# A change to a kernel

A Trainium2 kernel in raw Bass. Each change is traced through the code before it is run; then its result is given, and at the end why.

## The inputs

From the reference program:

~~~python
kernel_name = 'mk_adaln_d1_jaxref_r8_c929d4'
~~~

The reference program's inputs, by name, type and shape:

~~~text
L0_attn_x: float32 [16, 256, 128]
L0_attn_ln1_w: float32 [128]
L0_attn_Wq: float32 [128, 128]
L0_attn_Wk: float32 [128, 128]
L0_attn_Wv: float32 [128, 128]
L0_attn_rel_bias: float32 [32, 16]
L0_attn_scale: float32 [16]
L0_attn_Wo: float32 [128, 128]
L0_attn_ln2_w: float32 [128]
L0_attn_W1: float32 [128, 512]
L0_attn_W2: float32 [512, 128]
L0_ffn_gate_w: float32 [32, 128]
L0_ffn_w1: float32 [32, 128, 96]
L0_ffn_w3: float32 [32, 128, 96]
L0_ffn_w2: float32 [32, 96, 128]
L0_ffn_e_bias: float32 [32]
L0_c: float32 [16, 128]
L0_wmod: float32 [128, 768]
~~~

## The kernel

This version passes the check below. Parts that the changes do not touch are left out, as marked.

~~~python
from contextlib import ExitStack
import math
import numpy as np
import concourse.bass as bass
from concourse import mybir
ALU = mybir.AluOpType
ACT = mybir.ActivationFunctionType
F32 = mybir.dt.float32
BF16 = mybir.dt.bfloat16
I32 = mybir.dt.int32
U32 = mybir.dt.uint32
AX_X = mybir.AxisListType.X
RMAX = bass.bass_isa.ReduceOp.max
P = 128
NB, SEQ, D = 16, 256, 128
TPB = SEQ // P
NT = NB * TPB
H, HD = 16, 8
HID = 512
NBUCKET, MAXDIST = 32, 128
NE, TOPK, INNER = 32, 4, 96
LN_EPS, RMS_EPS, KQ_EPS = 1e-5, 1e-6, 1e-6
MASKED = -1e30
SAFE = -1.0
RL = 3 * P
UNITS = H // 2
HW = SEQ + P
UW = 2 * HW
QH = 4
DW = 144
YROWS = NT * P * TOPK
PARTS = 2
FIRST_PART = 12
NV = PARTS * NE
REGION = max(FIRST_PART, NB - FIRST_PART) * SEQ + P
DUMMY = NV * REGION
XTILES = NT * TOPK + NV
XG = 4
SLOTS = 64
LIVES = YROWS // (SLOTS * P)
YGROUP = 4
PGROUPS = FIRST_PART * TPB * TOPK // YGROUP
XSTEPS = XTILES // XG
GROUP = 4
BUFS = 8
PTILES = [FIRST_PART * TPB * TOPK + NE, (NB - FIRST_PART) * TPB * TOPK + NE]
NPAIR = NB // 2
S_A, S_B = 0, 2
PRE, CTX = 4, 6
def bucket_one_hot():
    out = np.zeros((NBUCKET, RL), np.float32)
    exact = NBUCKET // 2
    for d in range(1, SEQ):
        if d < exact:
            n = d
        else:
            big = np.log(np.float32(d) / np.float32(exact)) / np.float32(np.log(MAXDIST / exact))
            n = min(exact + int(np.float32(big * np.float32(NBUCKET - exact))), NBUCKET - 1)
        out[n, d + P - 1] = 1.0
    return out
def build(nc, x, ln1_w, Wq, Wk, Wv, rel_bias, scale, Wo, ln2_w, W1, W2, gate_w, w1, w3, w2, e_bias, c, wmod,
          onehot, out):
    ctx = ExitStack()
    with ctx:
        def sb(name, shape, dt=F32):
            return ctx.enter_context(nc.sbuf_tensor(name, shape, dt))
        def sem(name):
            return ctx.enter_context(nc.semaphore(name))
        def dram(name, shape):
            return nc.dram_tensor(name, shape, F32, kind="Internal").ap()
# ... lines 71 to 75 left out
        table = nc.dram_tensor("table", (PARTS, 4, P), I32, kind="Internal").ap()
        ident = sb("ident", [P, P])
        identb = sb("identb", [P, P], BF16)
        tri = sb("tri", [P, P], BF16)
# ... lines 80 to 106 left out
        X = sb("X", [P, NT, D])
        YQ = sb("YQ", [P, NT * D + GROUP * TPB * TOPK * DW])
        Y = YQ[:, 0:NT * D].rearrange("p (n d) -> p n d", d=D)
        BIAS = sb("BIAS", [P, UNITS, UW])
# ... lines 111 to 119 left out
        XH = sb("XH", [P, TPB, D])
        early = sb("early", [P, 2 * SEQ + UW])
        hT = [early[:, i * SEQ:(i + 1) * SEQ] for i in range(2)]
        HB = [sb(f"HB{i}", [P, TPB, D]) for i in range(2)]
        ssq = [sb(f"ssq{i}", [P, TPB]) for i in range(2)]
        hsq = sb("hsq", [P, TPB, D])
        QKN = sb("QKN", [P, 2 * TPB * P])
        QKR = sb("QKR", [P, 2 * TPB * P])
        sq = QKR
        RAW = [sb(f"RAW{i}", [P, TPB, 3 * D]) for i in range(2)]
        head_of = sb("head_of", [P, H])
        hmask = sb("hmask", [P, QH])
        QKT = YQ[:, NT * D:]
        QM = [QKT[:, i * (QH + 1) * SEQ:i * (QH + 1) * SEQ + QH * SEQ].rearrange("p (j t) -> p j t", j=QH)
              for i in range(2)]
        KT = [QKT[:, i * (QH + 1) * SEQ + QH * SEQ:(i + 1) * (QH + 1) * SEQ] for i in range(2)]
        VW = H // 4 * 32 + 16
        V = [sb(f"V{i}", [P, TPB, H // 4, VW]) for i in range(2)]
        v_flat = [V[i][:, :, :, :].rearrange("p t g x -> p t (g x)") for i in range(2)]
        NARG = 2 * TPB * H + TPB
# ... lines 140 to 144 left out
        L = [sb(f"L{i}", [P, UW]) for i in range(2)]
        LM = early[:, 2 * SEQ:]
        PR = [sb(f"PR{i}", [P, UW]) for i in range(4)]
        YT = sb("YT", [P, H // 8, SEQ])
        rden = sb("rden", [P, TPB, H])
        yss = sb("yss", [P, NT])
        YN = sb("YN", [P, TPB, D])
        YNT = sb("YNT", [P, SEQ])
# ... lines 153 to 161 left out
        ROWN = TPB * TOPK * DW
        h2_flat = [f[:, i * ROWN:(i + 1) * ROWN] for f, n in ((QKT, 4), (moda_flat, 3), (early, 1)) for i in range(n)]
        ROWS = [f.rearrange("p (t k w) -> p t k w", t=TPB, k=TOPK) for f in h2_flat]
        H2T = [YNT[:, :], YN[:, :, :].rearrange("p t d -> p (t d)")]
        H2E = [m[:, :, :].rearrange("p t d -> p (t d)") for m in (HB[1], hsq)]
        def h2t(b, n):
            return H2E[b] if at(b, 0, 1) else H2T[n % 2]
        XN = [QKN[:, i * SEQ:(i + 1) * SEQ].rearrange("p (t d) -> p t d", t=TPB) for i in range(2)]
# ... lines 170 to 175 left out
        OH = [sb(f"OH{i}", [P, TPB, TOPK, NE], BF16) for i in range(2)]
        OHT = sb("OHT", [P, TPB, TOPK, NE])
# ... lines 178 to 211 left out
        sg = [L[i][:, 0:XG * INNER] for i in range(2)]
        aa = [QKN[:, 0:XG * INNER], QKR[:, 0:XG * INNER]]
        aT = [hid[1][:, 0:2, :].rearrange("p a b -> p (a b)"), YT[:, :, :].rearrange("p a b -> p (a b)")]
        yidx = sb("yidx", [P, SLOTS + YGROUP], I32)
        tag = [sb(f"tag{i}", [P, XG, 2]) for i in range(4)]
        G = [f[:, i * TPB * TOPK * D:(i + 1) * TPB * TOPK * D].rearrange("p (t k d) -> p t k d", t=TPB, k=TOPK)
             for f, n in ((moda_flat, 4), (gates[0].rearrange("p b d -> p (b d)"), 2), (early, 1), (hid_flat[0], 1),
                          (w13, 6), (w2r[:, :, :].rearrange("p e d -> p (e d)"), 2)) for i in range(n)]
        EARLY = 8
        acc = [v_flat[0].rearrange("p t x -> p (t x)")[:, i * SEQ:(i + 1) * SEQ].rearrange(
            "p (t d) -> p t d", t=TPB) for i in range(4)]
        STEPS_M, STEPS_R, STEPS_G = 4, 11, 15
        def summed_on_pe(b):
            return b % 3 != 2
        PS = ctx.enter_context(nc.psum_tensor("PS", [P, 8, 512], F32))
        names = """ld_c ld_wm ident_ready ld_x0 ld_x ld_w ld_wo ld_v ld_b ld_e pool_c pool_s pool_n
# ... lines 228 to 230 left out
            ys_ready yr_ready pool_y xh_ready h_scaled h_ready h_kept xt_done hT_ready qkv_done raw_done sq_done ss_ready rs_done v_ready
            qn_done qkt_done
            qkt_act qkt_dve qk_done l_ready g_max g_in g_dve exp_done pv_done yt_ready o2_done o3_done o4_done
            ynt_ready o5_done y_ready
            c_s m_t m_tev m_hid relu_act w1_scaled m_z z_done
# ... lines 236 to 242 left out
        def at(b, *batches):
            return isinstance(b, int) and b in batches
        def bank(b, n=512, m=0):
            return PS[:, b, m:m + n]
        def pair_of(b, n):
            return [(b, n), (b + 1, n + 1)]
        ROW_BANKS = (0, 4)
        pairs = [pair_of(2 * k, 2 * (k % 2)) for k in range(NPAIR)]
        def scattered(n, batches=NB):
            return 16 * TPB * TOPK * len([b for b in range(batches) if b % BUFS == n])
        def part_of(b):
            return 0 if b < FIRST_PART else 1
        def all_turns(eng, turn, entered=False):
            def pair(k):
                return pairs[k] if 0 <= k < NPAIR else []
            def one(k):
                turn(pair(k), pair(k - 1), pair(k - 2) if k > 2 else [], pair(k + 1), k)
            for k in range(3 if entered else 2, NPAIR + 2):
                one(k)
        def z_bank(b, n, t):
            return bank(CTX + 1, P, SEQ + t * P) if at(b, 0, 1) else bank(3 + 4 * (n % 2), P, t * P)
        def settle(eng):
            eng.sem_inc(s["settled"], 1)
        class Steps:
            def __init__(self, eng, name, start=0, alone=False):
                self.eng, self.sem, self.n, self.at, self.alone = eng, s[name], start, 0, alone
            def __call__(self, ins):
                ins.then_inc(self.sem, 1)
                self.n += 1
                return ins
            def wait(self):
                self.eng.wait_ge(self.sem, self.at + self.n)
                if self.alone:
                    settle(self.eng)
# ... lines 277 to 293 left out
        def mean_var(dve, step, r, mean=mean, var=var, tmp=rstd, st1=st1, st2=st2):
            step.wait()
            step(dve.tensor_tensor(st1[:, r], stats[:, r, 1], stats[:, r, 4], ALU.add))
            step(dve.tensor_tensor(st2[:, r], stats[:, r, 1], stats[:, r, 4], ALU.subtract))
            step(dve.tensor_tensor(tmp[:, r], stats[:, r, 2], stats[:, r, 5], ALU.add))
            step.wait()
            step(dve.tensor_scalar(mean[:, r], st1[:, r], 0.5, None, ALU.mult))
            step(dve.scalar_tensor_tensor(st2[:, r], st2[:, r], 0.25, st2[:, r], ALU.mult, ALU.mult))
            step.wait()
            step(dve.scalar_tensor_tensor(var[:, r], tmp[:, r], 1.0 / D, st2[:, r], ALU.mult, ALU.add))
        def load_many(engine, table, at, top, n=8):
            return nc.values_load_multi_w_load_instructions(
                table[:, bass.ds(at, n)], engines=[engine], min_val=0, max_val=top,
                skip_runtime_bounds_check_because="every entry is clamped where the table is made")[1]
        def row_stats(dve, step, src):
            for n in range(NT):
                last = dve.bn_stats(stats[:, n, :], src[:, n, :])
            step(last)
        def tok(buf, b, t=0, n=1):
            return buf[:, bass.ds(b * TPB + t, n), :]
        def tok1(buf, b, t):
            return tok(buf, b, t).rearrange("p a d -> p (a d)")
        @block.sync
        def _(sp):
# ... lines 318 to 332 left out
            def rows_of_mod(first, n):
                return bass.AP(mod_rows.tensor, first * 6 * D, [[0, P], [6 * D, n], [1, 2 * D]])
            sp.dma_start(moda[:, 0:4, :, :].rearrange("p b m d -> p b (m d)"), rows_of_mod(0, 4)).then_inc(s["ld_moda0"], 16)
            sp.wait_ge(s["wr_dist"], 16)
            def replicate(j):
                sp.dma_start(dist_rep[j::QH, :, :].rearrange("h p l -> p h l"),
                             bass.AP(dist_row.tensor, j * RL, [[0, P], [QH * RL, QH], [1, RL]])
                             ).then_inc(s[f"rep_dist{j}"], 16)
            def skew(j):
                sp.wait_ge(s[f"rep_dist{j}"], 16)
                heads = BIAS[:, 2 * j:2 * j + 2, :].rearrange("p u (i w) -> p (u i) w", w=HW)
                for first, w in ((0, SEQ), (SEQ, P)):
                    src = bass.AP(dist_rep.tensor, j * P * RL + P, [[RL - 1, P], [QH * P * RL, QH], [1, w]])
                    sp.dma_start(heads[:, :, first:first + w], src).then_inc(s[f"ld_bias{j}"], 16)
# ... lines 347 to 365 left out
            sp.dma_start(bass.AP(xs.tensor, (REGION - P) * DW, [[DW, P], [REGION * DW, NV], [1, DW]]),
                         pad_row[:, :].unsqueeze(1).to_broadcast([P, NV, DW])).then_inc(s["zero_done"], 16)
            sp.dma_start(xs[DUMMY:DUMMY + P, :], pad_row[:, :]).then_inc(s["zero_done"], 16)
            sp.wait_ge(s["md_pe"], 1)
# ... lines 370 to 378 left out
            def zero_behind(first):
                for row in load_many(mybir.EngineType.SP, pads, first, DUMMY):
                    sp.dma_start(xs[bass.ds(row, P), :], pad_row[:, :]).then_inc(s["pad_done"], 16)
            def table_out(part):
                sp.wait_ge(s["t_ready"], part + 1)
                sp.dma_start(table[part].rearrange("j p -> p j"), tv[:, part, :], allow_slow_non_contiguous=True).then_inc(s["wr_t"], 16)
            def table_in(part):
                sp.wait_ge(s["wr_t"], 16 * (part + 1))
                n = 3 if part else 4
                sp.dma_start(treg[0:1, part:part + 2 * n - 1:2, :], table[part:part + 1, 0:n, :]).then_inc(s["ld_t"], 16)
                if part:
                    g = slice(PGROUPS, SLOTS * LIVES // YGROUP)
                    sp.dma_start(treg[0:1, 6, g], table[part:part + 1, 3, g]).then_inc(s["ld_t"], 16)
# ... lines 392 to 399 left out
            def rows_at(i):
                return load_many(mybir.EngineType.SP, rows_of, i * XG, DUMMY)
            def load_pair(rows, buf):
                for j in range(2 * XG):
                    sp.dma_start(xg[buf + j // XG][:, j % XG, :],
                                 xs[bass.ds(rows[j], P), :]).then_inc(s[f"x_rows{buf + j // XG}"], 16)
# ... lines 406 to 411 left out
            def load_four(i):
                for pair in range(2):
                    rows = rows_at(i + 2 * pair + 4)
                    sp.wait_ge(s["xt_ev"], i + 2 * pair + 2 + 2)
                    load_pair(rows, 2 * pair)
# ... lines 417 to 442 left out
        def _(pool):
# ... lines 444 to 482 left out
            STEPS_N = 13
            Y_STEPS, STATS_STEPS = 14, 20
            def scale_h(b, par):
                pool.wait_ge(s["xh_ready"], b + 1)
                settle(pool)
                pool.tensor_tensor(HB[par][:, :, :], XH[:, :, :], moda[:, bass.ds(b, 1), 1, :].to_broadcast([P, TPB, D]),
                                   ALU.mult).then_inc(s["h_scaled"], 1)
            def shift_h(b, par):
                pool.wait_ge(s["h_scaled"], b + 1)
                settle(pool)
                pool.tensor_tensor(HB[par][:, :, :], HB[par][:, :, :],
                                   moda[:, bass.ds(b, 1), 0, :].to_broadcast([P, TPB, D]), ALU.add).then_inc(s["h_ready"], 1)
            def keep_h(b, par):
                pool.wait_ge(s["h_ready"], b + 1)
                settle(pool)
                pool.tensor_copy(tok(Y, b, 0, TPB), HB[par][:, :, :]).then_inc(s["h_kept"], 1)
            def h_rows(b, par):
                if b >= 2:
                    pool.wait_ge(s["hT_ready"], b - 1)
                    settle(pool)
                scale_h(b, par)
                shift_h(b, par)
                keep_h(b, par)
            def squares(b, par):
                pool.wait_ge(s["raw_done"], b + 1)
                settle(pool)
                qk = RAW[par][:, :, 0:2 * D].rearrange("p t (q d) -> p t q d", q=2)
                pool.tensor_tensor(sq[:, :].rearrange("p (q t d) -> p t q d", q=2, t=TPB), qk, qk,
                                   ALU.mult).then_inc(s["sq_done"], 1)
            def norms(b, hb=None, par=None):
# ... lines 513 to 518 left out
                step(pool.tensor_tensor(arg[:, 0:nqk].rearrange("p (q t h) -> p q t h", q=2, t=TPB),
                                        nt1[:, 0:nqk].rearrange("p (q t h) -> p q t h", q=2, t=TPB),
                                        em[:, :].unsqueeze(1).unsqueeze(3).to_broadcast([P, 2, TPB, H]), ALU.add))
                step.wait()
                step(pool.tensor_scalar(rs[:, :].bitcast(I32), arg[:, :].bitcast(I32), -0.5, float(0x5f3759df),
# ... lines 524 to 545 left out
            def values(b, par):
                pool.wait_ge(s["rs_done"], b + 1)
                if not at(b, 0):
                    pool.wait_ge(s["pv_done"], (b - 1) * 4 + 2)
                settle(pool)
                for t in range(TPB):
                    last = pool.tensor_scalar(V[par][:, t, :, 0:4 * 32].rearrange("p g (c s) -> p c g s", s=32)[:, :, :, 0:HD],
                                              RAW[par][:, t, 2 * D:3 * D].rearrange("p (c g d) -> p c g d", c=QH, g=QH),
                                              rs[:, nqk + t:nqk + t + 1], None, ALU.mult)
                last.then_inc(s["v_ready"], 1)
            def row_max(b, units, guarded):
                for u in units if guarded else ():
                    pool.wait_ge(s["g_in"], b * UNITS + u + 1)
                    settle(pool)
                    pool.partition_all_reduce(LM[:, :], L[u % 2][:, :], P, RMAX).then_inc(s["g_max"], 1)
# ... lines 561 to 653 left out
            def attention(guarded):
                sequence(0, 0, guarded)
                with pool.Fori(0, 5) as two:
                    b = two * 2 + 1
                    sequence(b, 1, guarded)
                    sequence(b + 1, 0, guarded)
                for left in range(4, -1, -1):
                    sequence(NB - 1 - left, left % 2 ^ 1, guarded, left)
# ... lines 662 to 665 left out
            def scatter(g):
                for j in range(BUFS):
                    b = g * BUFS + j
                    pool.wait_ge(s["pos_ready"], b + 1)
                    pool.wait_ge(s["h2_copies"], b + 1)
                    settle(pool)
                    for t in range(TPB):
                        for k in range(TOPK):
                            pool.indirect_dma_start(
                                out=xs, out_offset=bass.IndirectOffsetOnAxis(
                                    ap=posi[j][:, t * TOPK + k:t * TOPK + k + 1], axis=0),
                                in_=ROWS[j][:, t, k, :], in_offset=None).then_inc(s[f"scat{j}"], 16)
# ... lines 678 to 689 left out
                        for j in range(YGROUP):
                            n = (half * groups + q) * YGROUP + j
                            pool.indirect_dma_start(
                                out=ys, out_offset=bass.IndirectOffsetOnAxis(ap=yidx[:, n:n + 1], axis=0),
                                in_=YQ[:, n * D:(n + 1) * D], in_offset=None).then_inc(s[f"yst{n // 16}"], 16)
            pool.wait_ge(s["ld_t"], 16)
            passes_of = treg[0:1, 6, :]
            for life in range(LIVES):
                y_rows(life)
        @block.scalar
        def _(act):
            xv = x.rearrange("b (t p) d -> p (b t) d", p=P)
            act.dma_start(X[:, 0:8, :], xv[:, 0:8, :]).then_inc(s["ld_x0"], 16)
            act.sem_inc(s["exp_done"], 2)
            act.wait_ge(s["ld_c"], 16)
            act.activation(cth[:, :], csb[:, :], ACT.Tanh, scale=0.5).then_inc(s["sc_act"], 1)
            for i in range(1, 4):
                act.dma_start(X[:, i * 8:(i + 1) * 8, :], xv[:, i * 8:(i + 1) * 8, :]).then_inc(s["ld_x"], 16)
            def make_hT(b, par):
                act.wait_ge(s["xt_done"], b + 1)
                if not at(b, 0, 1):
                    act.wait_ge(s["qkv_done"], b - 1)
                act.activation(hT[par][:, :], bank(CTX, SEQ), ACT.Copy)
                for t in range(TPB):
                    last = act.activation(hsq[:, t, :], HB[par][:, t, :], ACT.Square, accum_out=ssq[par][:, t:t + 1])
                last.then_inc(s["hT_ready"], 1)
            def raw(b, par):
                act.wait_ge(s["qkv_done"], b + 1)
                act.activation(RAW[par][:, :, :], PS[:, PRE:PRE + TPB, 0:3 * D], ACT.Copy).then_inc(s["raw_done"], 1)
            def qk_heads(b, par):
                act.wait_ge(s["qkt_done"], 2 * b + 1)
                act.activation(KT[par], bank(PRE, SEQ, SEQ), ACT.Copy)
                for j in range(2):
                    last = act.activation(QM[par][:, j, 0:SEQ - 1], bank(PRE, SEQ - 1, 1), ACT.Identity,
                                          scale=hmask[:, j:j + 1])
                last.then_inc(s["qkt_act"], 1)
            def exp(b, u):
                act.wait_ge(s["l_ready"], b * UNITS + u + 1 + 2)
                if u % 2 == 0:
                    act.wait_ge(s["pv_done"], b * 4 + u // 2 + 1)
                act.activation(PR[u % 4][:, :], L[u % 2][:, :], ACT.Exp).then_inc(s["exp_done"], 1)
            def context(b, half):
                act.wait_ge(s["pv_done"], b * 4 + 2 * half + 2 + 2)
                if half == 0 and not at(b, 0):
                    act.wait_ge(s["o2_done"], b)
                v = bank(CTX + half, SEQ)
                act.activation(YT[:, half, 1:SEQ], v[:, 0:SEQ - 1], ACT.Copy)
                act.activation(YT[:, half, 0:1], v[:, SEQ - 1:SEQ], ACT.Copy).then_inc(s["yt_ready"], 1)
            def yn_T(b):
                act.wait_ge(s["o4_done"], b + 1)
                act.activation(YNT[:, :], bank(CTX + 1, SEQ), ACT.Copy).then_inc(s["ynt_ready"], 1)
            def y_squares(b, dust):
                act.wait_ge(s["y_ready"], b + 1)
                for t in range(TPB):
                    c_ = b * TPB + t
                    last = act.activation(dust[:, t * D:(t + 1) * D], tok1(Y, b, t), ACT.Square, accum_out=yss[:, c_:c_ + 1])
                last.then_inc(s["ys_ready"], 1)
            def m_evac(b, n, at_=0):
                act.wait_ge(s["m_t"], b + 1)
                act.activation(mT[n % 2], bank(at_, SEQ), ACT.Copy).then_inc(s["m_tev"], 1)
            def relu(b, n, at_=1):
                act.wait_ge(s["m_hid"], b + 1)
                act.activation(hid[n % 2][:, :, :].rearrange("p (a c) t -> p a (c t)", a=2), PS[:, at_:at_ + 2, :],
                               ACT.Relu).then_inc(s["relu_act"], 1)
            def normal(b, n, k):
                act.wait_ge(s["ln_ready"], k + 1)
                for t in range(TPB):
                    c_ = (n % 2) * TPB + t
                    last = act.activation(XN[n % 2][:, t, :], tok1(X, b, t), ACT.Identity, bias=nmr_g[:, c_:c_ + 1],
                                          scale=rstd_g[:, c_:c_ + 1])
                last.then_inc(s["xn_ready"], 1)
            def modulated(b, n, at_=4):
                act.wait_ge(s["r_t"], b + 1)
                act.activation(h2t(b, n), bank(at_, SEQ), ACT.Identity, bias=modT[:, 0, b:b + 1], scale=modT[:, 1, b:b + 1]
                               ).then_inc(s["r_tev"], 1)
            def scored(b, n):
                act.wait_ge(s["r_lg"], b + 1)
                if b >= BUFS:
                    act.wait_ge(s[f"scat{b % BUFS}"], scattered(b % BUFS, b))
                act.activation(th[n % 2][:, :, :].rearrange("p t e -> p (t e)"), bank(5, TPB * NE),
                               ACT.Tanh, scale=0.5).then_inc(s["r_th"], 1)
            def routed(b, n):
                modulated(b, n)
                scored(b, n)
            def copies(b, n, at_=4):
                act.wait_ge(s["r_bk"], b + 1)
                act.activation(ROWS[b % BUFS][:, :, :, 0:D], bank(at_, SEQ).rearrange("p (t d) -> p t d", t=TPB).unsqueeze(2)
                               .to_broadcast([P, TPB, TOPK, D]), ACT.Copy)
                act.activation(ROWS[b % BUFS][:, :, :, D + 1], place_no[:, bass.ds(b * TPB * TOPK, TPB * TOPK)]
                               .rearrange("p (t k) -> p t k", t=TPB), ACT.Copy).then_inc(s["h2_copies"], 1)
            def sequence(b, par, first=False, left=NB):
                exp(b, 0)
# ... lines 782 to 786 left out
                else:
                    act.wait_ge(s["ys_ready"], GROUP)
                    relu(1 - left, 1 - left, PRE)
                exp(b, 2)
                exp(b, 3)
                if left >= 1:
                    qk_heads(b + 1, 1 - par)
                else:
                    act.wait_ge(s["qkt_done"], 2 * NB)
                    normal(0, 0, 0)
                exp(b, 4)
# ... lines 798 to 815 left out
            act.wait_ge(s["mt_pe"], 1)
            act.activation(modT[:, :, :].rearrange("p m b -> p (m b)"), bank(0, 2 * NB), ACT.Copy)
            make_hT(0, 0)
            raw(0, 0)
# ... lines 820 to 858 left out
            yn_T(NB - 1)
            act.activation(LM, zero[:, :].to_broadcast([P, UW]), ACT.Copy)
            m_evac(3, 3)
            routed(1, 1)
# ... lines 863 to 868 left out
            def silu(i, par):
                act.wait_ge(s["gu_pe"], i + 1)
                act.wait_ge(s["a_dve"], i + 1)
                act.activation(sg[par].rearrange("p (a b i) -> p a b i", a=2, b=2),
                               PS[:, 2 + 2 * par:4 + 2 * par, 0:4 * INNER]
                               .rearrange("p a (b g i) -> p a b g i", b=2, g=2)[:, :, :, 0, :],
                               ACT.Silu).then_inc(s["sg_act"], 1)
            def a_T(i, par):
                act.wait_ge(s["at_pe"], i + 1)
                act.wait_ge(s["y_pe"], i + 1)
                act.activation(aT[par][0:INNER, :], PS[0:INNER, 2 + 2 * par, :], ACT.Copy).then_inc(s["at_act"], 1)
            act.sem_inc(s["at_act"], 2)
            def rows_ev(i, par):
                act.wait_ge(s["xt_pe"], i + 1)
                act.activation(xgT[par], bank(par), ACT.Copy).then_inc(s["xg_ev"], 1)
            def clear(n):
                if n < SLOTS // XG * LIVES:
# ... lines 886 to 889 left out
                    if n >= SLOTS // XG and m % 16 == 0:
                        act.wait_ge(s[f"yst{m // 16}"], 16 * 16)
                    act.activation(YQ[:, m * D:(m + XG) * D], zero[:, :].to_broadcast([P, XG * D]), ACT.Copy)
                    act.activation(yidx[:, m:m + XG].bitcast(F32), zero[:, :].to_broadcast([P, XG]), ACT.Copy
                                   ).then_inc(s["yz"], 1)
                elif n < XSTEPS:
                    act.sem_inc(s["yz"], 1)
            def step(i):
                if i + 1 < XSTEPS:
                    silu(i + 1, (i + 1) % 2)
                if i + 2 < XSTEPS:
                    rows_ev(i + 2, i % 2)
                a_T(i, i % 2)
                clear(i + 2)
# ... lines 904 to 918 left out
        def _(pe):
            pe.sem_inc(s["pv_done"], 2)
            pe.wait_ge(s["ident_ready"], 1)
            pe.wait_ge(s["sc_dve"], 1)
            pe.transpose(bank(0, NB), cth[:, :], ident[0:NB, 0:NB]).then_inc(s["sc_pe"], 1)
            pe.wait_ge(s["sc_dve"], 2)
            pe.wait_ge(s["ld_wm"], 16)
# ... lines 926 to 929 left out
            pe.wait_ge(s["ld_w"], 16 * 5)
            pe.transpose(bank(4, NE), gate[:, :], ident[0:NE, 0:NE]).then_inc(s["gt_pe"], 1)
            pe.wait_ge(s["md_dve"], 1)
            for j in range(2):
                last = pe.transpose(bank(0, NB, j * NB), mrow[:, 3 + j, :], ident[0:NB, 0:NB])
            last.then_inc(s["mt_pe"], 1)
            pe.wait_ge(s["gt_dve"], 1)
            def h_T(b, par):
                pe.wait_ge(s["h_ready"], b + 1)
                if not at(b, 0):
                    pe.wait_ge(s["hT_ready"], b)
                if not at(b, 0, 1, 2):
                    pe.wait_ge(s["yt_ready"], 2 * (b - 3) + 1)
                for t in range(TPB):
                    last = pe.transpose(bank(CTX, P, t * P), HB[par][:, t, :], ident[:, :])
                last.then_inc(s["xt_done"], 1)
            def qkv(b, par):
                pe.wait_ge(s["hT_ready"], b + 1)
                if at(b, 1):
                    pe.wait_ge(s["raw_done"], 1)
                elif not at(b, 0):
                    pe.wait_ge(s["qkt_act"], b - 1)
                    pe.wait_ge(s["qkt_dve"], b - 1)
                for t in range(TPB):
                    last = pe.matmul(bank(PRE + t, 3 * D), hT[par][:, t * P:(t + 1) * P], wqkv[:, :], start=True, stop=True)
                last.then_inc(s["qkv_done"], 1)
            def qk_T(b, raws):
                pe.wait_ge(s["qn_done"], b + 1)
                pe.wait_ge(s["raw_done"], raws)
                for qk in range(2):
                    for t in range(TPB):
                        last = pe.transpose(bank(PRE, P, qk * SEQ + t * P), QKN[:, (qk * TPB + t) * P:(qk * TPB + t + 1) * P],
                                            ident[:, :])
                last.then_inc(s["qkt_done"], 1)
                for t in range(TPB):
                    last = pe.transpose(bank(PRE + 1, P, t * P), QKN[:, t * P:(t + 1) * P], ident[:, :])
                last.then_inc(s["qkt_done"], 1)
            def pair(b, par, j):
                if j == 0:
                    pe.wait_ge(s["qkt_act"], b + 1)
                if j == 2:
                    pe.wait_ge(s["qkt_dve"], b + 1)
                for half in range(2):
                    pe.wait_ge(s["l_ready"], b * UNITS + 2 * j + half + 1)
                    for quad in range(2 * half, 2 * half + 2):
                        r = slice(quad * QH * HD, (quad + 1) * QH * HD)
                        pe.matmul(bank(S_A + quad, SEQ), KT[par][r, 0:P], QM[par][r, j, :], start=True, stop=True)
                    for quad in range(2 * half, 2 * half + 2):
                        r = slice(quad * QH * HD, (quad + 1) * QH * HD)
                        last = pe.matmul(bank(S_A + quad, P, SEQ), KT[par][r, P:SEQ], QM[par][r, j, P:SEQ],
                                         start=True, stop=True)
                    last.then_inc(s["qk_done"], 1)
            def products(b, par, g, h_done=None):
                pe.wait_ge(s["exp_done"], b * UNITS + 2 * g + 2 + 2)
                if g == 0:
                    pe.wait_ge(s["v_ready"], b + 1)
                    pe.wait_ge(s["hT_ready"], h_done)
                    if not at(b, 0):
                        pe.wait_ge(s["yt_ready"], 2 * b - 1)
                if g == 2 and not at(b, 0):
                    pe.wait_ge(s["y_ready"], b)
                dst = bank(CTX + g // 2, SEQ)
                first = g * VW - (g % 2) * 16
                for j in range(4):
                    pr = PR[(2 * g + j // 2) % 4]
                    o = dst[32 * j:32 * j + 32, :]
                    pe.matmul(o, v_flat[par][:, 0, first + 32 * j:first + 32 * j + 32], pr[:, (j % 2) * HW:(j % 2) * HW + SEQ],
# ... lines 997 to 1003 left out
            def ctx_T(b, heads=None):
                pe.wait_ge(s["yt_ready"], 2 * b + 2)
                if heads is not None:
                    pe.wait_ge(s["qkt_act"], heads)
                    pe.wait_ge(s["qkt_dve"], heads)
                for t in range(TPB):
                    for g in range(H // 8):
                        last = pe.transpose(bank(PRE + t, P, g * P), YT[:, g, t * P:(t + 1) * P], ident[:, :])
                last.then_inc(s["o2_done"], 1)
            def yn_T(b):
                pe.wait_ge(s["o3_done"], b + 1)
                for t in range(TPB):
                    last = pe.transpose(bank(CTX + 1, P, t * P), YN[:, t, :], ident[:, :])
                last.then_inc(s["o4_done"], 1)
            def y_out(b):
                pe.wait_ge(s["ynt_ready"], b + 1)
                for t in range(TPB):
                    last = pe.matmul(bank(CTX + 1, P, SEQ + t * P), YNT[:, t * P:(t + 1) * P], wo[:, :], start=True, stop=True)
                last.then_inc(s["o5_done"], 1)
            def m_transposes(b, n, at_=0):
                pe.wait_ge(s["y_ready"], b + 1)
                if b % 2 == 0 and b >= 4:
                    pe.wait_ge(s["h2_copies"], b - 3)
                for t in range(TPB):
                    last = pe.transpose(bank(at_, P, t * P), tok1(Y, b, t), ident[:, :])
                last.then_inc(s["m_t"], 1)
            def hidden(b, n, at_=1):
                pe.wait_ge(s["m_tev"], b + 1)
                for ch in range(HID // P):
                    last = pe.matmul(bank(at_ + ch // 2, SEQ, (ch % 2) * SEQ), w1s[:, ch * P:(ch + 1) * P],
                                     mT[n % 2], start=True, stop=True)
                last.then_inc(s["m_hid"], 1)
            def mlp_out(b, n):
                pe.wait_ge(s["relu_act"], b + 1)
                if at(b, 3):
                    pe.wait_ge(s["y_ready"], NB)
                if not at(b, 0):
                    pe.wait_ge(s["z_done"], b)
                for t in range(TPB):
                    for ch in range(HID // P):
                        last = pe.matmul(z_bank(b, n, t), hid[n % 2][:, ch, t * P:(t + 1) * P], w2s[:, ch, :],
                                         start=(ch == 0), stop=(ch == HID // P - 1))
                last.then_inc(s["m_z"], 1)
            def row_transposes(b, n, copied, at_=4):
                pe.wait_ge(s["xn_ready"], b + 1)
                if copied > 0:
                    pe.wait_ge(s["h2_copies"], copied)
                for t in range(TPB):
                    last = pe.transpose(bank(at_, P, t * P), XN[n % 2][:, t, :], ident[:, :])
                last.then_inc(s["r_t"], 1)
            def scores(b, n, at_=4):
                pe.wait_ge(s["r_tev"], b + 1)
                if b > 0:
                    pe.wait_ge(s["r_th"], b)
                for t in range(TPB):
                    last = pe.matmul(bank(5, NE, t * NE), h2t(b, n)[:, t * P:(t + 1) * P], gateT[:, :],
                                     start=True, stop=True)
                last.then_inc(s["r_lg"], 1)
                for t in range(TPB):
                    last = pe.transpose(bank(at_, P, t * P), h2t(b, n)[:, t * P:(t + 1) * P], ident[:, :])
                last.then_inc(s["r_bk"], 1)
            def sequence(b, par, first=False, left=NB):
# ... lines 1066 to 1104 left out
                if left in (1, 2):
                    hidden(2 - left, 2 - left, PRE)
                if left == 0:
                    scores(0, 0)
# ... lines 1109 to 1123 left out
            def count(at, left, right, start=False):
                for k in range(TOPK):
                    last = pe.matmul(bank(6, NE, at * NE), left[:, :], right[:, k, :], start=start and k == 0, stop=True,
                                     skip_group_check=True)
                return last
            def all_before(n, half):
                count(2 * half, rest, OH[n % 2][:, 0, :, :])
                return count(2 * half, onesb, OH[n % 2][:, 1, :, :])
            def ranks(b, n):
                half = part_of(b)
                pe.wait_ge(s["r_mask"], b + 1)
                if b > 0:
                    all_before(n + 1, part_of(b - 1))
                if b not in (0, FIRST_PART):
                    count(2 * half + 1, rest, OH[(n + 1) % 2][:, 1, :, :])
                count(2 * half, tri, OH[n % 2][:, 0, :, :], start=at(b, 0))
                count(2 * half + 1, onesb, OH[n % 2][:, 0, :, :])
                count(2 * half + 1, tri, OH[n % 2][:, 1, :, :]).then_inc(s["r_rank"], 1)
# ... lines 1142 to 1186 left out
            def rows_T(i, buf, turn):
                pe.wait_ge(s[f"x_rows{buf}"], 16 * XG * (turn + 1))
                for j in range(XG):
                    last = pe.transpose(bank(buf % 2, P, j * P), xg[buf][:, j, 0:P], ident[:, :])
                last.then_inc(s["xt_pe"], 1)
            def gate_up(i, par, experts):
                pe.wait_ge(s["xg_ev"], i + 1)
                pe.wait_ge(s["at_act"], i + 1)
                settle(pe)
                for j, e in enumerate(experts):
                    last = pe.matmul(bank(2 + 2 * par + j // 2, 2 * INNER, (j % 2) * 2 * INNER),
                                     xgT[par][:, j * P:(j + 1) * P], w13[:, bass.ds(e * (2 * INNER), 2 * INNER)],
                                     start=True, stop=True)
                last.then_inc(s["gu_pe"], 1)
            def a_T(i, par):
                pe.wait_ge(s["a_dve"], i + 1 + 2)
                for j in range(XG):
                    last = pe.transpose(PS[0:INNER, 2 + 2 * par, j * P:(j + 1) * P], aa[par][:, j * INNER:(j + 1) * INNER],
                                        ident[:, :])
                last.then_inc(s["at_pe"], 1)
            def down(i, par, experts):
                pe.wait_ge(s["at_act"], i + 1 + 2)
                pe.wait_ge(s["y_ev"], i * XG + XG)
                settle(pe)
                for j, e in enumerate(experts):
                    last = pe.matmul(bank(6 + par, P, j * P), aT[par][0:INNER, j * P:(j + 1) * P], w2f[:, bass.ds(e * D, D)],
                                     start=True, stop=True)
                last.then_inc(s["y_pe"], 1)
            pe.sem_inc(s["y_pe"], 2)
            def experts(i, n):
                return load_many(mybir.EngineType.PE, e_of, i * XG, NE - 1, n * XG)
# ... lines 1218 to 1252 left out
            for b in range(NB):
                if summed_on_pe(b):
# ... lines 1255 to 1257 left out
                    for k in range(TOPK):
                        last = pe.matmul(bank(n % 4, SEQ), ident[:, :], G[b][:, :, k, :], start=(k == 0), stop=(k == TOPK - 1))
                    last.then_inc(s["ks_pe"], 1)
                    n += 1
        @block.vector
        def _(dve):
# ... lines 1264 to 1269 left out
            def layer_stats(first, n):
                for i in range(first, first + n):
                    last = dve.bn_stats(stats[:, i, :], X[:, i, :])
                st(last)
# ... lines 1274 to 1282 left out
                st.wait()
                st(dve.scalar_tensor_tensor(var[:, r], rstd[:, r], 1.0 / D, st2[:, r], ALU.mult, ALU.add))
                st.wait()
                st(dve.tensor_scalar(var[:, r], var[:, r], LN_EPS, None, ALU.add))
                st.wait()
                rsqrt(dve, st, rstd[:, r], var[:, r], st1[:, r], st2[:, r])
                st.wait()
            nqk = 2 * TPB * H
            def x_hat(b):
                if not at(b, 0):
                    dve.wait_ge(s["h_scaled"], b)
                for t in range(TPB):
                    last = dve.tensor_scalar(XH[:, t, :], tok1(X, b, t), mean[:, bass.ds(b * TPB + t, 1)],
                                              rstd[:, bass.ds(b * TPB + t, 1)], ALU.subtract, ALU.mult)
                last.then_inc(s["xh_ready"], 1)
            def sums(b, par):
                dve.wait_ge(s["sq_done"], b + 1)
                dve.tensor_reduce(nt1[:, 0:nqk], sq[:, :].rearrange("p (n d) -> p n d", d=HD), AX_X, ALU.add)
                dve.tensor_scalar(arg[:, nqk:], ssq[par][:, :], 1.0 / D, RMS_EPS, ALU.mult, ALU.add
                                  ).then_inc(s["ss_ready"], 1)
            def normalize_qk(b, par):
                dve.wait_ge(s["rs_done"], b + 1)
                for t in range(TPB):
                    last = dve.tensor_tensor(
                        QKN[:, :].rearrange("p (q t h d) -> p q t h d", q=2, t=TPB, h=H)[:, :, t, :, :],
                        RAW[par][:, t, 0:2 * D].rearrange("p (q h d) -> p q h d", q=2, h=H),
                        rs[:, 0:nqk].rearrange("p (q t h) -> p q t h", q=2, t=TPB)[:, :, t, :].unsqueeze(3)
                        .to_broadcast([P, 2, H, HD]), ALU.mult)
                last.then_inc(s["qn_done"], 1)
            def q_heads(b, par):
                dve.wait_ge(s["qkt_done"], 2 * b + 2)
                dve.tensor_tensor(QM[par][:, 2:QH, 0:SEQ - 1],
                                  bank(PRE + 1, SEQ - 1, 1).unsqueeze(1).to_broadcast([P, QH - 2, SEQ - 1]),
                                  hmask[:, 2:QH].unsqueeze(2).to_broadcast([P, QH - 2, SEQ - 1]), ALU.mult
                                  ).then_inc(s["qkt_dve"], 1)
            def plus_bias(b, u):
                dve.wait_ge(s["qk_done"], b * UNITS + u + 1)
                dve.wait_ge(s["exp_done"], b * UNITS + u + 1)
                at = S_A if u % 2 == 0 else S_B
                return dve.tensor_tensor(L[u % 2][:, :].rearrange("p (j w) -> p j w", j=2), PS[:, at:at + 2, 0:HW],
                                         BIAS[:, u, :].rearrange("p (j w) -> p j w", j=2), ALU.add)
            def add_guarded(b, u):
                plus_bias(b, u).then_inc(s["g_in"], 1)
                dve.wait_ge(s["g_max"], b * UNITS + u + 1)
                m = LM[:, :].rearrange("p (j w) -> p j w", j=2)
                v = L[u % 2][:, :].rearrange("p (j w) -> p j w", j=2)
                dve.tensor_tensor(m[:, :, P:SEQ], m[:, :, P:SEQ], m[:, :, SEQ:], ALU.max).then_inc(s["g_dve"], 1)
                dve.wait_ge(s["g_dve"], b * UNITS + u + 1)
                dve.tensor_tensor(v[:, :, 0:SEQ], v[:, :, 0:SEQ], m[:, :, 0:SEQ], ALU.subtract)
                dve.tensor_tensor(v[:, :, SEQ:], v[:, :, SEQ:], m[:, :, P:SEQ], ALU.subtract).then_inc(s["l_ready"], 1)
            def add_pair(b, j, guarded):
                for u in (2 * j, 2 * j + 1):
                    if guarded:
                        add_guarded(b, u)
                    else:
                        plus_bias(b, u).then_inc(s["l_ready"], 1)
            def normalize(b):
                dve.wait_ge(s["o2_done"], b + 1)
                v = PS[:, PRE:PRE + TPB, 0:H * 16].rearrange("p t (h s) -> p t h s", s=16)
                dve.reciprocal(rden[:, :, :], v[:, :, :, HD]).then_inc(s["c_s"], 1)
                dve.wait_ge(s["c_s"], b + 1)
                dve.tensor_tensor(YN[:, :, :].rearrange("p t (h d) -> p t h d", d=HD), v[:, :, :, 0:HD],
                                  rden[:, :, :].unsqueeze(3).to_broadcast([P, TPB, H, HD]), ALU.mult).then_inc(s["o3_done"], 1)
            def y_rows(b):
                dve.wait_ge(s["o5_done"], b + 1)
                dve.wait_ge(s["h_kept"], b + 1)
                dve.tensor_tensor(tok(Y, b, 0, TPB), bank(CTX + 1, SEQ, SEQ).rearrange("p (t d) -> p t d", t=TPB),
                                  tok(Y, b, 0, TPB), ALU.add).then_inc(s["y_ready"], 1)
            def zero_bias(j):
                dve.wait_ge(s[f"ld_bias{j}"], 32)
                dve.memset(BIAS[:, 2 * j:2 * j + 2, :].rearrange("p u (i w) -> p u i w", w=P)[:, :, 1:6:3, P - 1], 0.0)
                dve.memset(BIAS[:, 2 * j:2 * j + 2, :].rearrange("p u (i w) -> p u i w", w=P)[:, :, 2:6:3, P - 1], 0.0
                           ).then_inc(s["bias0"], 1)
                dve.wait_ge(s["bias0"], j + 1)
            def mlp_out(b, n, j):
# ... lines 1358 to 1369 left out
                dve.wait_ge(s["z_done"], b + 1 + 1)
                step(dve.tensor_tensor(zt[:, :, :], zt[:, :, :], gates[0][:, bass.ds(b, 1), :].to_broadcast([P, TPB, D]),
                                       ALU.mult))
                step.wait()
# ... lines 1374 to 1443 left out
            dve.wait_ge(s["ident_ready"], 1)
            st(dve.tensor_reduce(head_of[:, :], ident[:, :].rearrange("p (h d) -> p h d", h=H), AX_X, ALU.add))
            st.wait()
            st(dve.tensor_reduce(hmask[:, :], head_of[:, :].rearrange("p (c j) -> p j c", j=QH), AX_X, ALU.add))
            st.wait()
            st(dve.tensor_scalar(hmask[:, :], hmask[:, :], srep[:, 0:1], None, ALU.mult))
# ... lines 1450 to 1465 left out
            st.wait()
            st(dve.tensor_scalar(flagf[0:1, 3:4], flagf[0:1, 3:4], SAFE, -1.0, ALU.is_le, ALU.mult))
            st.wait()
            dve.tensor_scalar(flagi[0:1, 0:1], flagf[0:1, 3:4], 1.0, None, ALU.add).then_inc(s["flag_ready"], 1)
# ... lines 1470 to 1476 left out
            st(dve.tensor_tensor(arg[:, 0:nqk].rearrange("p (q t h) -> p q t h", q=2, t=TPB),
                                 nt1[:, 0:nqk].rearrange("p (q t h) -> p q t h", q=2, t=TPB),
                                 em[:, :].unsqueeze(1).unsqueeze(3).to_broadcast([P, 2, TPB, H]), ALU.add))
            st.wait()
            rsqrt(dve, st, rs[:, :], arg[:, :], nt1[:, :], nt2[:, :])
# ... lines 1482 to 1490 left out
            def attention(guarded):
                st.n = entered
                sequence(0, 0, guarded, first=True)
                with dve.Fori(0, 5) as two:
                    b = two * 2 + 1
                    sequence(b, 1, guarded)
                    sequence(b + 1, 0, guarded)
                dve.wait_ge(s["ld_v"], 16 * 5)
                dve.tensor_scalar(w1s[:, :], w1s[:, :], ln2[:, 0:1], None, ALU.mult).then_inc(s["w1_scaled"], 1)
                for left in range(4, -1, -1):
                    sequence(NB - 1 - left, left % 2 ^ 1, guarded, left=left)
# ... lines 1502 to 1526 left out
            def pick(b, j):
# ... lines 1528 to 1531 left out
                step.wait()
                step(dve.tensor_tensor(sel[:, :, :], score[:, :, :], ebias[:, :].unsqueeze(1).to_broadcast([P, TPB, NE]), ALU.add))
                step.wait()
                for t in range(TPB):
# ... lines 1536 to 1546 left out
                dve.tensor_tensor(OH[j % 2][:, :, :, :].rearrange("p t k e -> p (t k) e"),
                                  iota_v[:, half * NE:(half + 1) * NE].unsqueeze(1).to_broadcast([P, TPB * TOPK, NE]),
                                  ids.unsqueeze(2).to_broadcast([P, TPB * TOPK, NE]), ALU.is_equal
                                  ).then_inc(s["r_mask"], 1)
                dve.wait_ge(s["r_mask"], b + 1)
                step(dve.tensor_tensor(OHT[:, :, :, :], OH[j % 2][:, :, :, :],
                                       score[:, :, :].unsqueeze(2).to_broadcast([P, TPB, TOPK, NE]), ALU.mult))
                step.wait()
                step(dve.tensor_reduce(rk[:, :], oht, AX_X, ALU.add))
# ... lines 1556 to 1560 left out
                dve.tensor_tensor(ROWS[b % BUFS][:, :, :, D],
                                  rk[:, :].rearrange("p (t k) -> p t k", t=TPB),
                                  wsum[:, :].unsqueeze(2).to_broadcast([P, TPB, TOPK]), ALU.mult)
                assert step.n == STEPS_R - 2, step.n
            def place(b, j):
# ... lines 1566 to 1568 left out
                step(dve.tensor_tensor(OHT[:, :, :, :], OH[j % 2][:, :, :, :],
                                       bank(6, TPB * NE, part_of(b) * TPB * NE).rearrange("p (t e) -> p t e", t=TPB).unsqueeze(2)
                                       .to_broadcast([P, TPB, TOPK, NE]), ALU.mult))
                step.wait()
                step(dve.tensor_reduce(rk[:, :], oht, AX_X, ALU.add))
# ... lines 1574 to 1580 left out
            def counted(p):
                st(dve.tensor_copy(cnt[:, :], bank(6, NE, p * TPB * NE)))
# ... lines 1583 to 1664 left out
            def rows_ev(i, buf, first=False):
                dve.wait_ge(s["xt_pe"], i + 1)
                if not first:
                    dve.wait_ge(s["y_ev"], i * XG - XG)
                dve.tensor_copy(tag[buf][:, :, :], xg[buf][:, :, D:D + 2]).then_inc(s["xt_ev"], 1)
            def act_mul(i, par):
                dve.wait_ge(s["sg_act"], i + 1)
                dve.tensor_tensor(aa[par].rearrange("p (a b i) -> p a b i", a=2, b=2),
                                  sg[par].rearrange("p (a b i) -> p a b i", a=2, b=2),
                                  PS[:, 2 + 2 * par:4 + 2 * par, 0:4 * INNER]
                                  .rearrange("p a (b g i) -> p a b g i", b=2, g=2)[:, :, :, 1, :],
                                  ALU.mult).then_inc(s["a_dve"], 1)
            def y_evac(i, par, buf):
                slots = load_many(mybir.EngineType.DVE, slots_of, i * XG, SLOTS, XG)
                dve.wait_ge(s["y_pe"], i + 1 + 2)
                dve.wait_ge(s["yz"], i + 1)
                for k in range(XG):
                    dve.wait_ge(s["y_ev"], i * XG + (2 * XG + k))
                    settle(dve)
                    to = YQ[:, bass.ds(slots[k] * D, D)]
                    dve.scalar_tensor_tensor(to, bank(6 + par, D, k * D), tag[buf][:, k, 0:1], to, ALU.mult, ALU.add)
                    at_ = yidx[:, bass.ds(slots[k], 1)]
                    dve.tensor_tensor(at_, at_, tag[buf][:, k, 1:2], ALU.add).then_inc(s["y_ev"], 1)
            def step(i, n, left=XSTEPS):
                if left >= 1:
                    act_mul(i + 1, (n + 1) % 2)
                if left >= 2:
                    rows_ev(i + 2, (n + 2) % 4, first=at(i, 0, 1))
                if not at(i, 0):
                    y_evac(i - 1, (n + 1) % 2, (n + 3) % 4)
# ... lines 1695 to 1715 left out
            for b in range(NB):
                o = acc[b % 4]
                if summed_on_pe(b):
                    dve.wait_ge(s["ks_pe"], n + 1)
                    dve.tensor_tensor(o, bank(n % 4, SEQ).rearrange("p (t d) -> p t d", t=TPB),
                                      gates[1][:, b:b + 1, :].to_broadcast([P, TPB, D]), ALU.mult).then_inc(s["acc_s"], 1)
                    n += 1
                    dve.wait_ge(s["acc_s"], n)
                else:
# ... lines 1725 to 1729 left out
                    dve.wait_ge(s["sum_s"], 3 * m + 2)
                    dve.tensor_tensor(o, o, gates[1][:, b:b + 1, :].to_broadcast([P, TPB, D]), ALU.mult).then_inc(s["sum_s"], 1)
                    m += 1
                    dve.wait_ge(s["sum_s"], 3 * m)
                dve.tensor_tensor(tok(X, b, 0, TPB), tok(X, b, 0, TPB), o, ALU.add).then_inc(s["acc_ready"], 1)
NAMES = ["x", "ln1_w", "Wq", "Wk", "Wv", "rel_bias", "scale", "Wo", "ln2_w", "W1", "W2", "gate_w", "w1", "w3", "w2",
         "e_bias", "c", "wmod"]
def kernel(L0_attn_x, L0_attn_ln1_w, L0_attn_Wq, L0_attn_Wk, L0_attn_Wv, L0_attn_rel_bias, L0_attn_scale,
# ... lines 1738 to 1746 left out
    for name, value in zip(NAMES + ["onehot"], values):
        a = np.ascontiguousarray(value)
        arrays[f"in_{name}"] = a
        args.append(nc.dram_tensor(f"in_{name}", a.shape, mybir.dt.from_np(a.dtype), kind="ExternalInput").ap())
    out = nc.dram_tensor("out", (NB, SEQ, D), F32, kind="ExternalOutput").ap()
# ... lines 1752 to 1755 left out
~~~

## The check

Each version is built for the chip and then run in the instruction-level simulator with its race detector on. The run must end, and the outputs must be finite and agree with the reference within bounds. A version can fail by a data race, a semaphore race, a deadlock, NaN or inf, wrong values, a read of memory that it has not written, or a refusal by the build. The simulator fills memory that was never written with NaN and refuses most reads of bytes that still belong to an earlier tile. The race detector takes semaphore waits and drains, with what follows from them, as order. Queue order serves between TensorE's matmuls and transposes, except in the row-tile case below; on another engine it does not order a compute instruction's write after an earlier compute instruction's read, whatever the distance. It also counts as data races, when nothing orders them, two engines on one PSUM bank and 32-partition quadrant, reads included; two matmuls from different row tiles of one tiling mode into one bank and quadrant; and two Pool instructions in which different Q7 cores both read or both write the same 16 partitions, the cores being counted from each operand's start partition. A wait on an engine's compute instruction covers its earlier compute instructions. Most reads of SBUF or PSUM bytes last written under another tensor's name are refused, padding included.

## Change 1, to the kernel above

~~~diff
--- before.py
+++ after.py
@@ -960,10 +960,7 @@
                     for t in range(TPB):
                         last = pe.transpose(bank(PRE, P, qk * SEQ + t * P), QKN[:, (qk * TPB + t) * P:(qk * TPB + t + 1) * P],
                                             ident[:, :])
-                last.then_inc(s["qkt_done"], 1)
-                for t in range(TPB):
-                    last = pe.transpose(bank(PRE + 1, P, t * P), QKN[:, t * P:(t + 1) * P], ident[:, :])
-                last.then_inc(s["qkt_done"], 1)
+                last.then_inc(s["qkt_done"], 2)
             def pair(b, par, j):
                 if j == 0:
                     pe.wait_ge(s["qkt_act"], b + 1)
@@ -1312,7 +1309,7 @@
             def q_heads(b, par):
                 dve.wait_ge(s["qkt_done"], 2 * b + 2)
                 dve.tensor_tensor(QM[par][:, 2:QH, 0:SEQ - 1],
-                                  bank(PRE + 1, SEQ - 1, 1).unsqueeze(1).to_broadcast([P, QH - 2, SEQ - 1]),
+                                  bank(PRE, SEQ - 1, 1).unsqueeze(1).to_broadcast([P, QH - 2, SEQ - 1]),
                                   hmask[:, 2:QH].unsqueeze(2).to_broadcast([P, QH - 2, SEQ - 1]), ALU.mult
                                   ).then_inc(s["qkt_dve"], 1)
             def plus_bias(b, u):
~~~

### Trace

1. Hunk one, `qk_T` on TensorE: drops the two transposes of `QKN[:, t*P:(t+1)*P]` into `bank(PRE + 1, P, t * P)` (bank 5) and merges two increments of `qkt_done` by 1 into a single increment by 2 on the last transpose into bank PRE (bank 4). Hunk two, `q_heads` on VectorE: the PSUM operand moves from bank 5, columns 1..255, to bank 4, columns 1..255.

2. Values. In `qk_T`, qk=0 with t=0,1 writes bank 4 columns 0..255 from QKN columns 0..255. The removed pair wrote the same source to bank 5 columns 0..255. `bank(PRE, SEQ - 1, 1)` therefore holds the same q values as before. Shapes stay [P, 255], broadcast to [P, 2, 255]. One PSUM input and the SBUF `hmask` are legal for VectorE.

3. Semaphore counts. Before, `qkt_done` reached 2b+1 after bank 4 and 2b+2 after bank 5. Now it jumps from 2b to 2b+2. `qk_heads` waits for 2b+1: b=0 waits for 1 and is met at 2; b=7 waits for 15 and is met at 16; b=15 waits for 31 and is met at 32. `q_heads` waits for 2b+2: 2, 16, 32. The final `act.wait_ge(s["qkt_done"], 2 * NB)` is met at 32. No wait lacks its count.

4. Can an increment of 2 be refused? The code has `act.sem_inc(s["exp_done"], 2)` and `pe.sem_inc(s["pv_done"], 2)`, but those are not attached to an engine instruction. DMA instructions attach 16. The Trainium skill says compute semaphores increment by 1 in its key constraints; the language description says compute can increment by 1. Whether an attached 2 is refused is not shown by a printed line, so a small build risk remains.

5. Who touches bank 4 after the wait? ScalarE in `qk_heads(b)` waits for `qkt_done >= 2b+1`, then reads `bank(PRE, SEQ, SEQ)` (bank 4 columns 256..511) into KT and twice reads `bank(PRE, SEQ - 1, 1)` for QM, all on 128 partitions. VectorE in `q_heads(b)` waits for `qkt_done >= 2b+2`, then reads bank 4 columns 1..255 on 128 partitions.

6. Question: does something order these two reads? ScalarE's only wait in `qk_heads` is `qkt_done`; its increment `qkt_act` is waited on by TensorE in `pair` at j == 0, in `qkv` and in `ctx_T`. VectorE's waits in `q_heads` are only `qkt_done`. Its increment `qkt_dve` is waited on by TensorE in `pair` at j == 2, in `qkv` and in `ctx_T`. Neither engine waits for the other inside the helpers.

7. Could the calling sequence order them? The order of VectorE's calls is in the left-out `sequence` lines. ScalarE calls `qk_heads(b + 1, 1 - par)` after `exp(b, 3)` and before `exp(b, 4)`. For VectorE to be ordered after it, VectorE would first have to wait on something that follows `qkt_act >= b+2`: that is `l_ready`-gated scores of batch b+1 through `pair(b+1, 0)`, or `exp_done` from `exp(b, 4)`. `plus_bias(b, 6)` waits for `exp_done` at b*8+7; with the 2 seeded, that means five exps of batch b, thus `exp(b, 4)`. So a `q_heads(b+1)` placed after `add_pair(b, 3)` would be ordered behind ScalarE's reads, unless placed earlier.

8. The reverse order needs ScalarE to wait for VectorE. Between `exp(b, 3)` and `exp(b, 4)` the latter waits for `l_ready` b*8+7, that is, plus_bias(b, 4) with the seed of 2; `exp(b, 3)` waits for b*8+6. If VectorE ran `q_heads(b+1)` before add_pair(b, 2), `exp(b, 3)` would not cover it unless it preceded u=3's increment. `l_ready` is seeded in unseen lines; the +2 in `exp` matches a seed.

9. Does the design show the intent? The passing code duplicates q into another bank and splits the increment precisely so ScalarE uses bank 4 and VectorE uses bank 5, in parallel. `pair` likewise waits for `qkt_act` at j == 0 and `qkt_dve` only at j == 2, leaving the two free of each other. The start-up `qk_heads(0)` and `q_heads(0)`, both released by the one increment to 2 before any score exists, have no `exp_done` chain between them: `exp(0, 0)` needs batch 0's scores. `pair(0, 0)` waits for `qkt_act` 1, yet VectorE may reach `q_heads(0)` without any score wait, unless an unseen line places it after add_pair(0, 0).

10. What the skill says: on PSUM, two different engines on one bank and 32-partition quadrant at once collide, ScalarE read against VectorE read included. All four quadrants of bank 4 are shared here, and the check counts reads.

11. Removed writes to bank 5: later `qkv` and `ctx_T` overwrite with start or transpose, so no reader of bank 5 remains without its writer. The `raw_done` and `qn_done` waits remain.

12. Ranking: the bank 4 read pair released by the same increment is met first, at batch 0, with no printed ordering. A build refusal over the increment is less likely, and wrong values do not follow from the code. The forecast is a PSUM bank conflict, resting on call placement in left-out `sequence` lines.

Verdict before the run: it fails with a data race (chance of passing: 7 in 100).

### Result

The version failed with a data race.

~~~text
PsumBankConflict: PSUM bank conflict (core 0): Activation READ(PS) and the earlier DVE READ(PS) both use PSUM bank 4, partitions 0-31, and nothing orders them: the earlier instruction is DVE instruction #96 and engine Activation is only synchronized with DVE instructions through #93.
Prior Instruction I-10401 : DVE TensorTensor wait:S[qkt_done]>=2 out=[dt.float32@YQ_set+4608:[[8704, 128], [256, 2], [1, 255]]] in=[dt.float32@PS_set+2049:[[4096, 128], [0, 2], [1, 255]], dt.float32@hmask_set+2:[[4, 128], [1, 2], [0, 255]]] op=AluOpType.mult  update:S[qkt_dve]++1
Current Instruction I-4192 : ACT Activation wait:S[qkt_done]>=1 out=[dt.float32@YQ_set+5120:[[8704, 128], [1, 256]]] in=[dt.float32@PS_set+2304:[[4096, 128], [1, 256]], 0, 1, 0] func=ActivationFunctionType.Copy 
~~~

## Trying a fix

Steps 9 and 12 found it: DVE #96 is `q_heads(0)` reading bank 4 from column 1, Activation's current read is the `KT` copy from column 256, and Activation is synchronized with DVE only through #93. `q_heads` must wait for `qkt_act`, which follows all three ScalarE reads.

~~~diff
--- before.py
+++ after.py
@@ -1309,4 +1309,5 @@
             def q_heads(b, par):
                 dve.wait_ge(s["qkt_done"], 2 * b + 2)
+                dve.wait_ge(s["qkt_act"], b + 1)
                 dve.tensor_tensor(QM[par][:, 2:QH, 0:SEQ - 1],
                                   bank(PRE, SEQ - 1, 1).unsqueeze(1).to_broadcast([P, QH - 2, SEQ - 1]),
~~~

`qkt_act` reaches b+1 on the last activation of `qk_heads(b)`, so VectorE reads bank 4 only afterwards. The new risk is a deadlock if a left-out line calls `q_heads(b+1)` before `add_pair(b, 1)`, since ScalarE first runs `exp(b, 3)`. The later `qkt_dve` wait in `pair` makes a late call likely. A hidden bank 4 write that waits only for `qkt_act` is a smaller risk. Chance of passing: 86 in 100.

The patched version passed the check.

The run confirms that the wait orders the two readers of bank 4 and that no deadlock follows; the patched version was not run on a chip. It cures the fault and keeps the change whole, giving up, in every batch, whatever overlap `q_heads(b)` could have with the bank 4 reads of `qk_heads(b)`. The deadlock risk and the "late call" in the forecast were guesses at left-out `sequence` lines; the pass rules that deadlock out here, but beyond that does not show where the call stands.

## Why change 1 failed

PSUM is guarded by bank and 32-partition quadrant, not by column: two engines may not use one at once, reads against reads included. The rule is in the check and in the Trainium skill's PSUM page. Before the change VectorE had its own q in bank 5. On a chip, overlapping reads would raise `PSUM_COLLISION`, status 1004, with mostly wrong data. This kernel on a chip was not run.

The trace in hindsight. The forecast was right. Steps 5 and 6 decided it, and step 9 picked batch 0, where the message puts the pair. What steps 7 to 9 and 12 say of where VectorE calls `q_heads` rested on left-out lines; the message settles for batch 0 only that nothing ordered the pair. Step 4's doubt about an attached increment of 2 is settled for the build and the simulator: the patched version keeps that increment and passed. It is not settled for a chip.

To carry over. When a change removes a duplicate PSUM copy and points a second engine at the first bank, look for waits, direct or through another engine, that order the two readers, since two engines reading one bank and 32-partition quadrant at once collide even at different columns.
